# A change to a kernel

A Trainium2 kernel in raw Bass. Each change is traced through the code before it is run; then its result is given, and at the end why.

## The inputs

From the reference program:

~~~python
kernel_name = 'mk_cond_seq_d4_seqx_r4_7ec04a'
~~~

The reference program's inputs, by name, type and shape:

~~~text
x: float32 [4, 512, 256]
condB_gatescore: float32 [4]
itok_B_0_15: int32 [4]
itok_B_0_7: int32 [4]
itok_B_34_63: int32 [4]
fside_Bx16xSxS_0: float32 [4, 16, 512, 512]
mask_Bx1xSxS_bk0: bool [4, 1, 512, 512]
L0_cond_Wq: float32 [256, 256]
L0_cond_bq: float32 [256]
L0_cond_Wk: float32 [256, 256]
L0_cond_bk: float32 [256]
L0_cond_Wv: float32 [256, 256]
L0_cond_bv: float32 [256]
L0_cond_Wo: float32 [256, 256]
L0_cond_bo: float32 [256]
L0_cond_W1: float32 [256, 1024]
L0_cond_b1: float32 [1024]
L0_cond_W2: float32 [1024, 256]
L0_cond_b2: float32 [256]
L0_cond_gamma1: float32 [256]
L0_cond_beta1: float32 [256]
L0_cond_gamma2: float32 [256]
L0_cond_beta2: float32 [256]
L1_cond_down_W: float32 [64, 256]
L1_cond_down_b: float32 [64]
L1_cond_up_W: float32 [256, 64]
L1_cond_up_b: float32 [256]
L1_cond_expert_W: float32 [16, 64, 64]
L1_cond_expert_b: float32 [16, 64]
L1_cond_domain_emb: float32 [16, 64]
L1_cond_ln_gamma: float32 [256]
L1_cond_ln_beta: float32 [256]
L2_cond_Wi: float32 [8, 256, 1024]
L2_cond_bi: float32 [8, 1024]
L2_cond_Wo: float32 [8, 1024, 256]
L2_cond_bo: float32 [8, 256]
L2_cond_gamma: float32 [8, 256]
L2_cond_beta: float32 [8, 256]
L3_cond_W_ada: float32 [256, 512]
L3_cond_b_ada: float32 [512]
L3_cond_Wq: float32 [256, 256]
L3_cond_bq: float32 [256]
L3_cond_Wk: float32 [256, 256]
L3_cond_bk: float32 [256]
L3_cond_Wv: float32 [256, 256]
L3_cond_bv: float32 [256]
L3_cond_Wo: float32 [256, 256]
L3_cond_bo: float32 [256]
L3_cond_W1: float32 [256, 1024]
L3_cond_b1: float32 [1024]
L3_cond_W2: float32 [1024, 256]
L3_cond_b2: float32 [256]
L3_cond_g2: float32 [256]
L3_cond_beta2: float32 [256]
~~~

## The kernel

This version passes the check below. Parts that the changes do not touch are left out, as marked.

~~~python
from contextlib import ExitStack
import concourse.bass as bass
from concourse import mybir
P = 128
B, S, D, F = 4, 512, 256, 1024
H, DH = 16, 16
NT = S // P
ND = D // P
NF = F // P
A = 64
E16, E8 = 16, 8
GH = 4
HH = H // 2
UNITS = H * NT
QUADS = UNITS // GH
BATCH = 4 * GH
BATCHES = UNITS // BATCH
PT_RING = 8
ROW_RING = 32
BIAS_RING = 6
# ... lines 21 to 35 left out
PI_LIMIT = 3.1415925
ROUND = 12582912.0
RSQRT_MAGIC = 1597463007.0
# ... lines 39 to 44 stand in the diff
BIAS_AT = 3
VEC_LAG = 3
SUM_AT = 17
# ... lines 48 to 52 left out
SLOTS = 4
RSQRT_STEPS = 4 + 3 * 3
def at(tick, engine, step, *args):
    EVENTS.append((tick, engine, step, args))
# ... lines 57 to 89 left out
def plan_ffn(t, s, f):
    for j, (dt, da) in enumerate(zip((0, 0, 1, 3, 4, 5, 7, 8), (1, 1, 1, 5, 5, 5, 8, 8))):
        at(t + dt, "pe", "hidden", s, f, j)
        at(t + da, "a", "gelu", s, f, j)
    for i in range(NT):
# ... lines 95 to 100 stand in the diff
        at(t + i + 1, "v", "residual", s, l, i)
def qkv0(t, s):
    plan_turn(t, s, 0)
# ... lines 104 to 125 left out
def block3(t, s):
# ... lines 127 to 129 left out
def norm(k):
    return lambda t, s: plan_norm(t, s, k)
STACKS_AT = [(-6, 5)] + [(-28, 4)] * 2 + [(-7, 4)] + [(-28, 4)] * 3 + [(-7, 4)]
BESIDE = [
    [(0, norm(0), 1), (6, qkv0, 1), (24, norm(0), 2)],
    [(11, qkv0, 2), (12, norm(1), 0), (23, block0, 0), (48, norm(3), 0), (55, block2, 0), (72, norm(4), 0)],
    [(21, block0, 1), (15, norm(1), 1), (22, norm(5), 0), (46, qkv3, 0), (47, norm(3), 1), (58, block2, 1),
     (54, norm(0), 3), (76, norm(4), 1)],
    [(15, qkv0, 3), (19, norm(1), 2), (27, block0, 2), (28, norm(5), 1), (52, norm(3), 2)],
    [(11, qkv3, 1), (12, norm(6), 0), (23, block2, 2), (40, block3, 0), (41, norm(4), 2), (48, norm(5), 2)],
# ... lines 140 to 148 stand in the diff
plan_norm(-20, 0, 0)
at(-14, "v", "setup_scale")
qkv0(-14, 0)
# ... lines 152 to 155 left out
at(22, "v", "setup_weights")
for _a, _stages in enumerate(BESIDE):
    if _a:
# ... lines 159 to 170 stand in the diff
            at(last_tick("pe", "hidden", s0, f0) + 1, "sp", "w1", s, f)
            at(last_tick("pe", "ff_out", s0, f0) + 1, "sp", "w2", s, f)
        else:
            at(0, "sp", "w1", s, f)
            at(0, "sp", "w2", s, f)
    at(1, "sp", "expert", 0)
    at(24, "sp", "rows", 0)
    at(25, "sp", "bias_first")
    for s in range(1, B):
        at(last_tick("a", "expert", s - 1) + 1, "sp", "expert", s)
# ... lines 181 to 184 left out
def dense_steps(engine):
    steps = {}
    for t, e, step, args in EVENTS:
        if e == engine:
            steps.setdefault(t, []).append((step, args))
    return steps
def order(engine, step, key):
    found = sorted(((t, n, key(args)) for n, (t, e, st, args) in enumerate(EVENTS) if e == engine and st == step),
                   key=lambda x: x[:2])
    out = {}
    for _, _, k in found:
# ... lines 196 to 212 stand in the diff
        kind = "v" if e[0] == "v" else e
        cost = {"v": V_LOAD, "a": A_LOAD}.get(kind, {}).get(step, 0)
        load[kind, t] = load.get((kind, t), 0) + cost
    sides, v, a = [], 0.0, 0.0
    for U in range(ALL_UNITS):
        t = U + VEC_LAG
        n = 4 if ATTENTIONS[min(t, ALL_UNITS - 1) // UNITS][1] else (min(t, ALL_UNITS - 1) // (2 * GH) % NT + 1)
        biased = ATTENTIONS[min(t, ALL_UNITS - 1) // UNITS][1]
        v = 0.75 * v + (8 if biased else 1 + 1.4 * n) + sum(load.get(("v", t + d), 0) for d in (-1, 0)) / 2
# ... lines 222 to 236 left out
def build(nc, T, out):
    with ExitStack() as ctx:
# ... lines 239 to 242 left out
        ident = sb("ident", [P, P])
# ... lines 244 to 252 left out
        b2 = [sb(f"b2_{l}", [P, D]) for l in range(2)]
        b1 = [sb(f"b1_{l}", [P, NF]) for l in range(3)]
        norm_w = [sb(f"norm_w{l}", [P, 4]) for l in range(3)]
        w1 = sb("w1", [P, ND, F])
# ... lines 257 to 268 left out
        xy = [sb(f"xy{i}", [P, NT, D]) for i in range(B)]
        x1 = sb("x1", [P, NT, D])
        h = sb("h", [P, NT, D])
        hT = sb("hT", [P, ND, S])
# ... lines 273 to 276 left out
        gT = sb("gT", [P, NF, S])
        bias = sb("bias", [P, BIAS_RING, 2, S])
# ... lines 279 to 285 left out
        spread = sb("spread", [P, 2 * P])
        ctxn = sb("ctxn", [P, ND, S])
        parts = [gT[:, 0:6, :].rearrange("p n t -> p (n t)").bitcast(BF16)[:, 3 * S * i:3 * S * (i + 1)]
                 .rearrange("p (n t) -> p n t", t=S) for i in range(4)]
        rest = [gT[:, 6 + i, :] for i in range(2)]
        aT = gT[0:A, 0, :]
        eT = sb("eT", [A + 1, S])
        stats = sb("stats", [P, NT, 6])
# ... lines 294 to 308 left out
        bank = [ctx.enter_context(nc.psum_tensor(f"bank{i}", [P, S], F32)) for i in range(8)]
        score_bank, turn_bank, ctx_bank, dense_bank = bank[0:2], bank[2:4], bank[4], bank[5:8]
# ... lines 311 to 318 left out
        x_in = [sem(f"x_in{s}") for s in range(B)]
# ... lines 320 to 323 left out
        w1_in = sem("w1_in")
# ... lines 325 to 327 left out
        tok = [sem(f"tok{k}") for k in range(6)]
        t_psum = sem("t_psum")
        hT_a = sem("hT_a")
        hT_v = sem("hT_v")
# ... lines 332 to 350 left out
        ctx_norm = sem("ctx_norm")
        wo_psum = sem("wo_psum")
        wo_done = sem("wo_done")
        f1_psum = sem("f1_psum")
        g_done = sem("g_done")
        f2_psum = sem("f2_psum")
        ff_done = sem("ff_done")
        res_pool = sem("res_pool")
# ... lines 359 to 363 left out
        stored = sem("stored")
        ctx.enter_context(nc.allow_non_contiguous_dma(reason="vectors of a few hundred elements, features on the partitions"))
        block = ctx.enter_context(nc.Block())
        def unit(U):
# ... lines 368 to 386 stand in the diff
            _, _, _, t, _, _, hd, _ = unit(UNITS * a + n % (UNITS // 2) * 2)
            src = T["fside_Bx16xSxS_0"][ATTENTIONS[a][0], hd:hd + 3:2, t * P:(t + 1) * P, :]
            eng.dma_start(bias[:, n % BIAS_RING, :, :], src.rearrange("h p k -> p h k")).then_inc(bias_in[n % BIAS_RING], 16)
        def stack(eng, s, l, c):
            a, hs = ATT[s, l], slice(c * HH, (c + 1) * HH)
            eng.wait_ge(parts_out[2 * c], 16 * PARTS_Q * (a + 1))
            eng.wait_ge(parts_out[2 * c + 1], 16 * PARTS_K * (a + 1))
            if a:
                eng.wait_ge(s_psum, UNITS * (a - 1) + UNITS // 2 * (c + 1))
            for r, k, q0, k0 in STACK:
                rows = slice(r * DH, (r + k) * DH)
                eng.dma_start(qs[rows, hs, :],
                              q_dram[hs, q0:q0 + k].rearrange("h p d t -> (p d) h t")).then_inc(stack_in[c], 16)
                eng.dma_start(ks[rows, hs, :],
                              k_dram[hs, k0:k0 + k].rearrange("h p d t -> (p d) h t")).then_inc(stack_in[c], 16)
        @block.sync
        def _(sp):
            sp.dma_start(xy[0][:], T["x"][0].rearrange("(t p) d -> p t d", p=P)).then_inc(x_in[0], 16)
            sp.dma_start(norm_w[0][:, 0:2], T["L0_cond_gamma1"].rearrange("(c p) -> p c", p=P)).then_inc(load_a, 16)
            sp.dma_start(norm_w[0][:, 2:4], T["L0_cond_beta1"].rearrange("(c p) -> p c", p=P)).then_inc(load_a, 16)
# ... lines 407 to 413 left out
            sp.dma_start(idx[:, 0:B], T["itok_B_0_15"].unsqueeze(0)).then_inc(load_a, 16)
            sp.dma_start(idx[:, B:2 * B], T["itok_B_0_7"].unsqueeze(0)).then_inc(load_a, 16)
            for s in range(1, B):
                sp.dma_start(xy[s][:], T["x"][s].rearrange("(t p) d -> p t d", p=P)).then_inc(x_in[s], 16)
# ... lines 418 to 422 left out
            def load_w1(s, f):
                n = FFN[s, f]
                if n:
                    sp.wait_ge(f1_psum, NF * n)
                sp.dma_start(w1[:], ffn_source(s, f, 1).rearrange("(c p) n -> p c n", p=P)).then_inc(w1_in, 16)
# ... lines 428 to 432 left out
            def parts_to_dram(s, l, i):
                a, c, is_k = ATT[s, l], i // 2, i % 2
                hs = slice(c * HH, (c + 1) * HH)
                if a:
                    sp.wait_ge(stack_in[c], 96 * a)
                sp.wait_ge(lo_done, 4 * a + i + 1)
                dram, n = (k_dram, PARTS_K) if is_k else (q_dram, PARTS_Q)
# ... lines 440 to 445 stand in the diff
                    load_bias(sp, n)
            def expert(s):
# ... lines 448 to 453 left out
            def rows(s):
                if s:
                    sp.wait_ge(hT_a, TURN[s - 1, 4] + 1)
                    sp.wait_ge(hT_v, TURN[s - 1, 4] + 1)
                else:
                    sp.wait_ge(ada_out, 16)
                e8 = sp.value_load(idx[0:1, B + s:B + s + 1], min_val=0, max_val=E8 - 1)
                sp.dma_start(b1[1][:], T["L2_cond_bi"][bass.ds(e8, 1)].rearrange("a (j p) -> p (a j)", p=P)).then_inc(rows_in, 16)
                for j, name in enumerate(["L2_cond_bo", "L2_cond_gamma", "L2_cond_beta"]):
                    sp.dma_start(l2row[:, j, :], T[name][bass.ds(e8, 1)].rearrange("a d -> (a d)").partition_broadcast(P)).then_inc(rows_in, 16)
# ... lines 464 to 470 stand in the diff
                if 0 <= V < ALL_UNITS and V % 2 == 1 and V // UNITS in BIASED and bias_pair(V) + BIAS_RING < BIAS_PAIRS:
                    sp.wait_ge(pt_psum, V + 1)
# ... lines 473 to 478 stand in the diff
            def const(ins):
                n_const[0] += 1
                ins.then_inc(consts, 1)
                pool.wait_ge(consts, n_const[0])
            const(pool.memset(ident[:], 0.0))
            const(pool.affine_select(out=ident[:], in_=ident[:], compare_op=ALU.not_equal, fill=1.0, base=0,
# ... lines 485 to 528 left out
            pool.tensor_scalar(wq[1][:], wq[1][:], 0.25, None, ALU.mult).then_inc(setup_p, 1)
            pool.wait_ge(setup_p, 2)
            pool.tensor_scalar(bqk[1][:, 0:4:2], bqk[1][:, 0:4:2], 0.25, None, ALU.mult).then_inc(setup_p, 1)
# ... lines 532 to 535 left out
            def res(ins):
                pooled[0] += 1
                ins.then_inc(res_pool, 1)
            def res_landed():
                pool.wait_ge(res_pool, pooled[0])
            def res_l0(s):
                pool.wait_ge(tok[1], NT * NTH[s, 1] + NT)
# ... lines 543 to 547 left out
                res_landed()
            def res_l2(s):
                pool.wait_ge(rows_in, 16 * ROW_LOADS * (s + 1))
                pool.wait_ge(t_psum, TURN[s, 3] + 1)
                for t in range(NT):
                    res(pool.tensor_tensor(xy[s][:, t, :], xy[s][:, t, :], l2row[:, 0, :], ALU.add))
                res_landed()
            def res_l3(s):
                pool.wait_ge(tok[5], NT * NTH[s, 5] + NT)
# ... lines 557 to 562 stand in the diff
            def mask_term(m):
                pool.wait_ge(mask_in[m % 2], 16 * (m // 2 + 1))
                for keys in (slice(0, PIECE), slice(PIECE, S)):
                    pool.tensor_scalar(negmask[:, m % NT, keys], maskraw[:, m % 2, keys], NEG, None, ALU.mult).then_inc(mask_neg, 1)
                pool.wait_ge(mask_neg, 2 * (m + 1))
                if m + 2 < NT * B:
                    mask_load(m + 2)
            def mask_pair(n, t):
                pool.wait_ge(bias_in[n % BIAS_RING], 16 * (n // BIAS_RING + 1))
                for i in range(PIECES):
                    keys = slice(i % 2 * PIECE, (i % 2 + 1) * PIECE)
                    b_n = bias[:, n % BIAS_RING, i // 2, keys]
                    pool.tensor_tensor(b_n, b_n, negmask[:, t, keys], ALU.add).then_inc(masked, 1)
# ... lines 576 to 582 stand in the diff
                    _, _, c, t, e, j, _, _ = unit(V)
                    if c == 0 and e == 0 and j == 0:
                        mask_term(NT * ATTENTIONS[V // UNITS][0] + t)
                    mask_pair(bias_pair(V), t)
                for step, args in steps.get(U, []):
                    do[step](*args)
        @block.scalar
        def _(act):
# ... lines 591 to 601 left out
            def copy(U):
                a, l, c, t, e, j, hd, n = unit(U)
                act.wait_ge(pt_psum, U + 1)
                if U >= PT_RING:
                    act.wait_ge(ctx_psum, (U - PT_RING) // GH + 1)
                act.activation(pT[:, U % PT_RING, 0:n // P, :],
                               turn_bank[U % 2][:, 0:n].rearrange("p (k q) -> p k q", q=P),
                               ACT.Identity).then_inc(pt_a, 1)
            def spread_copy(p):
                act.wait_ge(spread_psum, p + 1)
                if p:
                    act.wait_ge(ctx_norm, p)
                act.activation(spread[:], ctx_bank[:, 2 * P:4 * P], ACT.Identity).then_inc(spread_done, 1)
            def feature_half(s, k):
                act.wait_ge(t_psum, TURN[s, k] + 1)
                w = {0: 0, 1: 1, 5: 2}.get(k)
                if w is None:
                    act.activation(hT[:, 0, :], dense_bank[0][:], ACT.Identity).then_inc(hT_a, 1)
# ... lines 620 to 625 stand in the diff
                if a:
                    act.wait_ge(parts_out[i], 16 * (PARTS_K if i % 2 else PARTS_Q) * a)
                act.activation(parts[i][:, 0, :], dense_bank[QK_BANK[i]][:], ACT.Identity,
                               bias=bqk[l][:, i:i + 1]).then_inc(hi_done, 1)
            def mid(s, l, i):
                act.wait_ge(rest_done, 4 * ATT[s, l] + i + 1)
                act.activation(parts[i][:, 1, :], rest[i % 2], ACT.Identity).then_inc(mid_done, 1)
            def gelu(s, f, j):
                n = FFN[s, f]
                if j == 0:
                    for i in range(4):
                        act.wait_ge(parts_out[i], 16 * (PARTS_K if i % 2 else PARTS_Q) * QKV_BEFORE[s, f])
                if f == 1 and j == 0:
                    act.wait_ge(rows_in, 16 * ROW_LOADS * (s + 1))
# ... lines 640 to 645 stand in the diff
            def expert(s):
                act.wait_ge(ad_psum, 5 * ADAPT[s] + 3)
                act.wait_ge(ad_wt, 2 * ADAPT[s] + 2)
                act.activation(eT[0:A, :], dense_bank[1][0:A, :], ACT.Identity, bias=exp_b[:, 2:3]).then_inc(ad_act, 1)
            def store(s):
                act.wait_ge(ff_done, 2 * FFN[s, 2] + 2)
                act.dma_start(out[s].rearrange("(t p) d -> p t d", p=P), xy[s][:]).then_inc(stored, 16)
            def setup_sin():
                act.wait_ge(setup_v, SETUP_ANGLES)
                act.activation(sin_t[:, 14:16, :], sin_t[:, 12:14, :], ACT.Sin).then_inc(setup_a, 1)
# ... lines 656 to 662 stand in the diff
            for U in range(FIRST, max(LAST + 1, ALL_UNITS + NORM_AT)):
                V = U - ACT_LAG
                if 0 <= V < ALL_UNITS and ON_ACT[V]:
# ... lines 666 to 670 left out
                    spread_copy(V // BATCH)
                if U == 16:
                    act.wait_ge(load_b, 16 * LOADS_B)
# ... lines 674 to 680 stand in the diff
            def step(ins):
                n_setup[0] += 1
                ins.then_inc(setup_v, 1)
# ... lines 684 to 720 left out
            def setup_weights():
# ... lines 722 to 725 left out
                step(v.tensor_copy(down_t[:], dense_bank[1][:, 0:ND * A].rearrange("p (c a) -> p c a", a=A)))
                step(v.tensor_copy(up_t[0:A, :], dense_bank[2][0:A, 0:D]))
                assert n_setup[0] == SETUP_V
            def state(s, k):
                return x1 if k == 1 else xy[s]
            def stats_of(s, k, i):
                if k == 0:
                    v.wait_ge(x_in[s], 16)
                for t in (2 * i, 2 * i + 1):
# ... lines 735 to 748 stand in the diff
                elif i == 2:
                    ins = v.tensor_scalar(bits.bitcast(I32), var.bitcast(I32), 1, None, ALU.logical_shift_right)
                elif i == 3:
                    ins = v.tensor_scalar(guess.bitcast(I32), bits.bitcast(I32), -1.0, RSQRT_MAGIC, ALU.mult, ALU.add)
                elif i % 3 == 1:
                    ins = v.tensor_tensor(sq, guess, guess, ALU.mult)
                elif i % 3 == 2:
                    ins = v.scalar_tensor_tensor(out=bits, in0=sq, scalar=-0.5, in1=var, op0=ALU.mult, op1=ALU.mult)
                else:
                    ins = v.scalar_tensor_tensor(out=guess, in0=bits, scalar=1.5, in1=guess, op0=ALU.add, op1=ALU.mult)
                if i:
                    count[0] += 1
                ins.then_inc(vec, 1)
                chain[0] = count[0]
# ... lines 763 to 765 left out
            def apply(s, k, i):
                v.wait_ge(vec, chain[0])
                if k in (0, 1, 6):
                    for t in (2 * i, 2 * i + 1):
                        v.tensor_scalar(h[:, t, :], state(s, k)[:, t, :], mv[:, t, 0:1], rstd[:, t:t + 1],
                                        ALU.subtract, ALU.mult).then_inc(tok[min(k, 5)], 1)
                else:
# ... lines 773 to 775 left out
                    for t in (2 * i, 2 * i + 1):
                        count[0] += 1
                        v.scalar_tensor_tensor(out=y[:, t, :], in0=y[:, t, :], scalar=mv[:, t, 0:1], in1=norm_rows(k)[0],
                                               op0=ALU.subtract, op1=ALU.mult).then_inc(vec, 1)
            def apply_late(s, k, i):
                y = xy[s]
                v.wait_ge(vec, count[0])
                for t in (2 * i, 2 * i + 1):
                    ins = v.scalar_tensor_tensor(out=y[:, t, :], in0=y[:, t, :], scalar=rstd[:, t:t + 1],
# ... lines 785 to 788 left out
                    else:
                        ins.then_inc(tok[3 if k == 3 else 4], 1)
                if k == 4:
                    v.wait_ge(vec, count[0])
            def feature_half(s, k):
                v.wait_ge(t_psum, TURN[s, k] + 1)
                w = {0: 0, 1: 1, 5: 2}.get(k)
                if w is None:
                    v.tensor_copy(hT[:, 1, :], dense_bank[1][:]).then_inc(hT_v, 1)
# ... lines 798 to 803 stand in the diff
                                       in1=parts[i][:, 0, :], op0=ALU.add, op1=ALU.subtract).then_inc(rest_done, 1)
            def lo(s, l, i):
                v.wait_ge(mid_done, 4 * ATT[s, l] + i + 1)
                v.tensor_tensor(parts[i][:, 2, :], rest[i % 2], parts[i][:, 1, :],
                                ALU.subtract).then_inc(lo_done, 1)
            def values_out(s, l, i):
                a = ATT[s, l]
# ... lines 811 to 813 left out
                for t in (2 * i, 2 * i + 1):
                    v.tensor_tensor(va[a % 2][:, t, :, 0:3:2, :],
                                    dense_bank[V_BANK[i]][:, (t % 2) * D:(t % 2 + 1) * D].rearrange("p (h e d) -> p h e d", e=2, d=DH),
                                    bv[l][:].rearrange("p (h e d) -> p h e d", e=2, d=DH), ALU.add).then_inc(v_done, 1)
            def pairs(psum):
                return psum[:].rearrange("p (t d) -> p t d", d=D)
            def residual(s, l, i):
                v.wait_ge(wo_psum, 2 * ATT[s, l] + i + 1)
                tt = slice(2 * i, 2 * i + 2)
                dst = xy[s] if l else x1
                link(v.tensor_tensor(dst[:, tt, :], pairs(dense_bank[i]), xy[s][:, tt, :], ALU.add))
                v.tensor_tensor(dst[:, tt, :], dst[:, tt, :], bo[l][:].unsqueeze(1).broadcast_to([P, 2, D]),
                                ALU.add).then_inc(wo_done, 1)
# ... lines 827 to 836 stand in the diff
                if f == 0:
                    for t in (2 * i, 2 * i + 1):
                        v.scalar_tensor_tensor(out=xy[s][:, t, :], in0=x1[:, t, :], scalar=gate[:, s:s + 1],
                                               in1=xy[s][:, t, :], op0=ALU.mult, op1=ALU.add).then_inc(tok[2], 1)
                        v.wait_ge(tok[2], NT * NTH[s, 2] + t + 1)
            def expert(s):
                v.wait_ge(ad_psum, 5 * ADAPT[s] + 1)
                v.tensor_copy(exp_wt[:], dense_bank[2][0:A, 0:A]).then_inc(ad_wt, 1)
                v.wait_ge(expert_in, 16 * EXPERT_LOADS * (s + 1))
                v.tensor_tensor(exp_b[:, 2:3], exp_b[:, 0:1], exp_b[:, 1:2], ALU.add).then_inc(ad_wt, 1)
            def up_add(s, i):
                v.wait_ge(ad_psum, 5 * ADAPT[s] + 4 + i)
                tt = slice(2 * i, 2 * i + 2)
                v.tensor_tensor(xy[s][:, tt, :], pairs(dense_bank[UP_BANK[i]]), xy[s][:, tt, :], ALU.add).then_inc(up_done, 1)
                v.wait_ge(up_done, 2 * ADAPT[s] + i + 1)
            def maxima(U):
# ... lines 853 to 857 left out
                else:
# ... lines 859 to 861 left out
                    v.tensor_tensor_reduce(out=prob_of(U), in0=score_bank[U % 2][:], in1=prob_of(U), scale=-1.0,
                                           scalar=3e38, op0=ALU.add, op1=ALU.min, accum_out=m).then_inc(max_done, 1)
            def copy(U):
                a, l, c, t, e, j, hd, n = unit(U)
                v.wait_ge(pt_psum, U + 1)
                if U >= PT_RING:
                    v.wait_ge(ctx_psum, (U - PT_RING) // GH + 1)
                v.tensor_copy(pT[:, U % PT_RING, 0:n // P, :],
                              turn_bank[U % 2][:, 0:n].rearrange("p (k q) -> p k q", q=P)).then_inc(pt_v, 1)
            def invert(p):
                u = BATCH * p % ROW_RING
                v.wait_ge(p_done, BATCH * (p + 1))
                link(v.reciprocal(rinv[:].rearrange("p (t j e) -> p t e j", e=2, j=GH),
                                  rsum[:, u:u + BATCH].rearrange("p (t e j) -> p t e j", e=2, j=GH)))
# ... lines 876 to 879 left out
            def normalize(p):
                a, b = divmod(p, BATCHES)
                c, t = b // 2, b % 2 * 2
# ... lines 883 to 891 stand in the diff
            small = [dense_steps(f"v{i}") for i in range(SLOTS)]
            def slot(i, U):
                for name, args in small[i].get(U, []):
                    do[name](*args)
            for U in range(FIRST, max(LAST + 1, ALL_UNITS + NORM_AT + 1)):
                slot(0, U)
# ... lines 898 to 916 left out
        def _(pe):
            def dense_banks_free(upto):
                if upto["qkv"]:
                    pe.wait_ge(v_done, 4 * upto["qkv"])
                    pe.wait_ge(rest_done, 4 * upto["qkv"])
                if upto["ffn"]:
                    pe.wait_ge(ff_done, 2 * upto["ffn"])
                if upto["out"]:
                    pe.wait_ge(wo_done, 2 * upto["out"])
                if upto["up"]:
                    pe.wait_ge(up_done, 2 * upto["up"])
                if upto["turn"]:
                    pe.wait_ge(hT_a, upto["turn"])
                    pe.wait_ge(hT_v, upto["turn"])
            issued = {"up": 0, "qkv": 0, "ffn": 0, "out": 0, "turn": 0}
            def turn_tokens(s, k):
                dense_banks_free(issued)
                src = h if k in (0, 1, 5) else xy[s]
                for t in range(NT):
                    pe.wait_ge(tok[k], NT * NTH[s, k] + t + 1)
                    for c in range(ND):
# ... lines 938 to 943 stand in the diff
            def qk(s, l, i):
                if i == 0:
                    hT_ready(s, 0 if l == 0 else 4)
# ... lines 947 to 951 left out
                if i == 2:
                    pe.wait_ge(v_done, 4 * ATT[s, l] + 2)
                if i == 3:
                    pe.wait_ge(rest_done, 4 * ATT[s, l] + 1)
                w, c0 = (wk[l] if i % 2 else wq[l]), (i // 2) * P
                for c in range(ND):
                    mm = pe.matmul(dense_bank[QK_BANK[i]][:], w[:, c, c0:c0 + P], hT[:, c, :], start=c == 0, stop=c == ND - 1)
                mm.then_inc(qk_psum, 1)
                if i == 3:
                    issued["qkv"] += 1
            def v_rows(s, l, i):
                if i:
                    pe.wait_ge(rest_done, 4 * ATT[s, l] + 2)
                for t in (2 * i, 2 * i + 1):
                    for c in range(ND):
                        mm = pe.matmul(dense_bank[V_BANK[i]][:, (t % 2) * D:(t % 2 + 1) * D], hT[:, c, t * P:(t + 1) * P],
# ... lines 968 to 974 stand in the diff
                    for c in range(ND):
# ... lines 976 to 982 stand in the diff
                if j == 0:
                    hT_ready(s, (1, 3, 5)[f])
                    pe.wait_ge(w1_in, 16 * (n + 1))
                if j >= 3:
                    pe.wait_ge(g_done, NF * n + j - 2)
                for c in range(ND):
                    mm = pe.matmul(dense_bank[FF_BANK[j]][:], w1[:, c, j * P:(j + 1) * P], hT[:, c, :],
                                   start=c == 0, stop=c == ND - 1)
                mm.then_inc(f1_psum, 1)
            def ff_out(s, f, t):
# ... lines 993 to 1006 stand in the diff
                pe.wait_ge(ff_done, 2 * FFN[s, 0] + 2)
                pe.transpose(dense_bank[2][0:A, 0:A], exp_w[:], ident[0:A, 0:A]).then_inc(ad_psum, 1)
            def down(s):
# ... lines 1010 to 1012 left out
                for c in range(ND):
                    mm = pe.matmul(dense_bank[0][0:A, :], down_t[:, c, :], hT[:, c, :], start=c == 0, stop=c == ND - 1)
                mm.then_inc(ad_psum, 1)
            def expert(s):
                pe.wait_ge(ad_act, 2 * ADAPT[s] + 1)
                pe.wait_ge(ad_wt, 2 * ADAPT[s] + 1)
                pe.matmul(dense_bank[1][0:A, :], exp_wt[:], aT, start=True, stop=True).then_inc(ad_psum, 1)
            def up(s):
                pe.wait_ge(ad_act, 2 * ADAPT[s] + 2)
                for t in range(NT):
                    mm = pe.matmul(dense_bank[UP_BANK[t // 2]][:, (t % 2) * D:(t % 2 + 1) * D], eT[:, t * P:(t + 1) * P],
                                   up_t[:], start=True, stop=True)
                    if t % 2:
                        mm.then_inc(ad_psum, 1)
                issued["up"] += 1
            def setup():
# ... lines 1029 to 1031 left out
                for c in range(ND):
                    mm = pe.matmul(dense_bank[0][0:B, :], sin_t[:, 22 + c, :], w_ada[:, c, :], start=c == 0, stop=c == ND - 1)
                mm.then_inc(setup_t, 1)
                for c in range(ND):
                    mm = pe.transpose(dense_bank[1][:, c * A:(c + 1) * A], down_raw[:, c * P:(c + 1) * P], ident[0:A, 0:A])
                mm.then_inc(setup_t, 1)
                for c in range(ND):
                    mm = pe.transpose(dense_bank[2][0:A, c * P:(c + 1) * P], up_raw[:, c, :], ident[:])
# ... lines 1040 to 1046 stand in the diff
                mm = pe.matmul(score_bank[U % 2][:, 0:n], qs[:, hd, t * P:(t + 1) * P], ks[:, hd, 0:n],
                               start=True, stop=l == 1)
                if l == 0:
                    mm = pe.matmul(score_bank[U % 2][:, n - P:n], identb[:], causal[:], start=False, stop=True)
                mm.then_inc(s_psum, 1)
# ... lines 1052 to 1055 left out
            def turn(U):
# ... lines 1057 to 1060 left out
                for k in range(n // P):
                    mm = pe.transpose(turn_bank[U % 2][:, k * P:(k + 1) * P], prob_of(U)[:, k * P:(k + 1) * P], ident[:])
                mm.then_inc(pt_psum, 1)
            def values(w):
                a, l, c, t, e, _, _, n = unit(GH * w)
                copied(GH * (w + 1))
                if w % QUADS == 0:
# ... lines 1068 to 1077 stand in the diff
            def spread_sums(p):
                pe.wait_ge(inv_done, p + 1)
                if p:
                    pe.wait_ge(spread_done, p)
                for w in range(2):
# ... lines 1083 to 1089 stand in the diff
                if U == 0:
                    pe.wait_ge(consts, CONSTS)
                if 0 <= U < ALL_UNITS:
                    scores(U)
                V = U - TURN_LAG
                if 0 <= V < ALL_UNITS:
                    turn(V)
                V = U - VALUES_AT
                if 0 <= V < ALL_UNITS and V % GH == 0:
# ... lines 1099 to 1104 left out
QK_BANK = (2, 0, 1, 2)
V_BANK = (1, 0)
FF_BANK = (2, 0, 1, 2, 0, 1, 2, 0)
FF_OUT_BANK = (1, 2)
UP_BANK = (2, 0)
# ... lines 1110 to 1124 left out
def kernel(**inputs):
# ... lines 1126 to 1131 left out
    half = D // 2
    step = np.float32(-math.log(10000.0) / (half - 1))
# ... lines 1134 to 1140 left out
~~~

## The check

Each version is built for the chip and then run in the instruction-level simulator with its race detector on. The run must end, and the outputs must be finite and agree with the reference within bounds. A version can fail by a data race, a semaphore race, a deadlock, NaN or inf, wrong values, a read of memory that it has not written, or a refusal by the build. The simulator fills memory that was never written with NaN and refuses most reads of bytes that still belong to an earlier tile.

## Change 1, to the kernel above

~~~diff
--- before.py
+++ after.py
@@ -39,6 +39,9 @@
 ATTENTIONS = [(0, 0), (1, 0), (2, 0), (0, 1), (3, 0), (1, 1), (2, 1), (3, 1)]
 ATT = {sl: a for a, sl in enumerate(ATTENTIONS)}
 ALL_UNITS = UNITS * len(ATTENTIONS)
+LAST_ATT = len(ATTENTIONS) - 1
+LAST_SEQ = ATTENTIONS[LAST_ATT][0]
+HALF = S // 2
 BIASED = {a: n for n, a in enumerate(a for a, (_, l) in enumerate(ATTENTIONS) if l == 1)}
 TURN_LAG = 2
 ACT_LAG = 3
@@ -95,6 +98,25 @@
         at(t + 9 + i, "pe", "ff_out", s, f, i)
     at(t + 11, "v", "ff_add", s, f, 0)
     at(t + 13, "v", "ff_add", s, f, 1)
+def plan_half(t, s, i):
+    at(t, "pe", "project", s, 1, i)
+    at(t + 1, "v", "residual", s, 1, i)
+    at(t + 2, "v", "stats", s, 6, i)
+    for r in range(RSQRT_STEPS):
+        at(t + 3 + r // SLOTS, f"v{r % SLOTS}", "rsqrt", s, 6, r, i)
+    at(t + 6, "v", "apply", s, 6, i)
+    at(t + 7, "p", "res_l3_half", s, i)
+    at(t + 7, "pe", "turn_half", s, i)
+    at(t + 8, "v", "feature_cols", s, i)
+    at(t + 8, "a", "feature_cols", s, i)
+    t += 10
+    for j, (dt, da) in enumerate(zip((0, 0, 1, 3, 4, 5, 7, 8), (1, 1, 1, 5, 5, 5, 8, 8))):
+        at(t + dt, "pe", "hidden_cols", s, i, j)
+        at(t + da, "a", "gelu_cols", s, i, j)
+    for x in range(2):
+        at(t + 9 + x, "pe", "ff_out", s, 2, 2 * i + x)
+    at(t + 11, "v", "ff_add", s, 2, i)
+    at(t + 12, "sp", "store_half", s, i)
 def plan_out(t, s, l):
     for i in range(2):
         at(t + i, "pe", "project", s, l, i)
@@ -140,9 +162,8 @@
     [(11, qkv3, 2), (12, norm(1), 3), (23, block0, 3), (48, norm(3), 3)],
     [(11, block2, 3), (12, norm(6), 1), (28, block3, 1), (29, norm(4), 3), (36, norm(5), 3), (45, qkv3, 3)],
     [(9, norm(6), 2), (15, block3, 2)],
-    [(9, norm(6), 3), (15, block3, 3)],
 ]
-OUTPUT_AT = [None, 8, 8, 12, 8, 8, 8, 8, 8]
+OUTPUT_AT = [None, 8, 8, 12, 8, 8, 8, 8]
 for _a, (_s, _l) in enumerate(ATTENTIONS):
     for _c, _t in enumerate(STACKS_AT[_a]):
         at(UNITS * _a + _t, "a" if _a + _c == 0 else "sp", "stack", _s, _l, _c)
@@ -159,12 +180,16 @@
         plan_out(UNITS * _a + OUTPUT_AT[_a], *ATTENTIONS[_a - 1])
     for _t, _plan, _s in _stages:
         _plan(UNITS * _a + _t, _s)
+HALF_AT = [40, 72]
+for _i, _t in enumerate(HALF_AT):
+    plan_half(UNITS * LAST_ATT + _t, LAST_SEQ, _i)
 def last_tick(engine, step, *args):
     return max(t for t, e, st, a in EVENTS if e == engine and st == step and a[:len(args)] == args)
 def first_tick(engine, step, *args):
     return min(t for t, e, st, a in EVENTS if e == engine and st == step and a[:len(args)] == args)
 def plan_loads():
-    ffns = sorted((first_tick("pe", "hidden", s, f), s, f) for s in range(B) for f in range(3))
+    ffns = sorted((first_tick("pe", "hidden_cols" if (s, f) == (LAST_SEQ, 2) else "hidden", *((s,) if (s, f) == (LAST_SEQ, 2) else (s, f))), s, f)
+                  for s in range(B) for f in range(3))
     for n, (_, s, f) in enumerate(ffns):
         if n:
             _, s0, f0 = ffns[n - 1]
@@ -196,17 +221,21 @@
         out.setdefault(k, len(out))
     return out
 TURN = order("pe", "turn_tokens", lambda a: a)
+TURN[LAST_SEQ, 5] = len(TURN)
 NTH = {(s, k): sum(1 for x in TURN if x[1] == k and TURN[x] < n) for (s, k), n in TURN.items()}
+NTH[LAST_SEQ, 5] = sum(1 for x in TURN if x[1] == 5) - 1
 FFN = order("pe", "hidden", lambda a: a[:2])
+FFN[LAST_SEQ, 2] = len(FFN)
 QKV = order("pe", "qk", lambda a: a[:2])
 OUTP = order("pe", "project", lambda a: a[:2])
 QKV_BEFORE = {sf: sum(1 for t, e, st, a in EVENTS if e == "pe" and st == "qk" and a[2] == 0 and t < t0)
               for t0, sf in sorted((t, a[:2]) for t, e, st, a in EVENTS if e == "pe" and st == "hidden" and a[2] == 0)}
+QKV_BEFORE[LAST_SEQ, 2] = len(ATTENTIONS)
 ADAPT = order("pe", "down", lambda a: a[0])
 assert QKV == ATT and OUTP == ATT and all(ADAPT[s] == s for s in range(B))
-V_LOAD = {"stats": 8, "rsqrt": 2, "apply": 9, "apply_late": 9, "feature_half": 7, "rest": 8, "lo": 8, "v": 8, "residual": 14,
+V_LOAD = {"stats": 8, "rsqrt": 2, "apply": 9, "apply_late": 9, "feature_half": 7, "feature_cols": 4, "rest": 8, "lo": 8, "v": 8, "residual": 14,
           "ff_add": 12, "expert": 3, "up_add": 7}
-A_LOAD = {"feature_half": 7, "hi": 7, "mid": 7, "gelu": 10, "down": 20, "expert": 6}
+A_LOAD = {"feature_half": 7, "feature_cols": 4, "hi": 7, "mid": 7, "gelu": 10, "gelu_cols": 8, "down": 20, "expert": 6}
 def copy_sides():
     load = {}
     for t, e, step, _ in EVENTS:
@@ -368,19 +397,25 @@
             a, u = divmod(U, UNITS)
             l = ATTENTIONS[a][1]
             c, t, e, j = u // (2 * NT * GH), u // (2 * GH) % NT, u // GH % 2, u % GH
+            if a == LAST_ATT:
+                t, c = u // (4 * GH), u // (2 * GH) % 2
             return a, l, c, t, e, j, HH * c + 2 * j + e, (t + 1) * P if l == 0 else S
         def bias_pair(U):
             return (BIASED[U // UNITS] * UNITS + U % UNITS) // 2
         def prob_of(U):
             _, l, _, _, _, _, _, n = unit(U)
             return prob[:, U % 3, 0:n] if l == 0 else bias[:, bias_pair(U) % BIAS_RING, U % 2, :]
-        def res_count(s, layer):
+        def ff_out_bank(s, f, i):
+            return 1 if (s, f) == (LAST_SEQ, 2) else FF_OUT_BANK[i]
+        def res_count(s, layer, i_half=1):
             name, n = {0: ("res_l0", 2), 2: ("res_l2", 1), 3: ("res_l3", 1)}[layer]
             total = 0
             for _, _, step, args in sorted((t, i, st, a) for i, (t, e, st, a) in enumerate(EVENTS)
                                            if e == "p" and st.startswith("res")):
-                total += NT * (2 if step == "res_l0" else 1)
+                total += {"res_l0": 2 * NT, "res_l3_half": NT // 2}.get(step, NT)
                 if step == name and args[0] == s:
+                    return total
+                if step == "res_l3_half" and (s, layer) == (LAST_SEQ, 3) and args[1] == i_half:
                     return total
         def load_bias(eng, n):
             a = [x for x in BIASED if BIASED[x] == n // (UNITS // 2)][0]
@@ -440,6 +475,10 @@
                 for j in range(n):
                     sp.dma_start(dram[hs, j].rearrange("h d t -> h (d t)"),
                                  parts[i][:, j % 3, :]).then_inc(parts_out[i], 16)
+            def store_half(s, i):
+                sp.wait_ge(ff_done, 2 * FFN[s, 2] + i + 1)
+                tt = slice(2 * i, 2 * i + 2)
+                sp.dma_start(out[s].rearrange("(t p) d -> p t d", p=P)[:, tt, :], xy[s][:, tt, :]).then_inc(stored, 16)
             def bias_first():
                 sp.wait_ge(setup_v, SETUP_V)
                 for n in range(BIAS_RING):
@@ -464,7 +503,7 @@
                 sp.dma_start(ada[:], ada_dram[s].partition_broadcast(P)).then_inc(rows_in, 16)
             steps = dense_steps("sp")
             do = {"parts": parts_to_dram, "stack": lambda s, l, c: stack(sp, s, l, c), "w1": load_w1, "w2": load_w2,
-                  "expert": expert, "rows": rows, "bias_first": bias_first}
+                  "expert": expert, "rows": rows, "store_half": store_half, "bias_first": bias_first}
             sp.wait_ge(load_a, 16 * LOADS_A)
             for U in range(FIRST, LAST + 1):
                 V = U - BIAS_AT
@@ -473,6 +512,7 @@
                     load_bias(sp, bias_pair(V) + BIAS_RING)
                 for step, args in steps.get(U, []):
                     do[step](*args)
+            sp.wait_ge(stored, 16 * (B + 1))
         @block.gpsimd
         def _(pool):
             n_const = [0]
@@ -557,6 +597,11 @@
                 for t in range(NT):
                     res(pool.tensor_tensor(xy[s][:, t, :], xy[s][:, t, :], b2[1][:], ALU.add))
                 res_landed()
+            def res_l3_half(s, i):
+                pool.wait_ge(tok[5], NT * NTH[s, 5] + 2 * (i + 1))
+                for t in (2 * i, 2 * i + 1):
+                    res(pool.tensor_tensor(xy[s][:, t, :], xy[s][:, t, :], b2[1][:], ALU.add))
+                res_landed()
             def mask_load(m):
                 pool.dma_start(maskraw[:, m % 2, :],
                                T["mask_Bx1xSxS_bk0"][m // NT, 0, m % NT * P:(m % NT + 1) * P, :]).then_inc(mask_in[m % 2], 16)
@@ -576,7 +621,7 @@
                 pool.wait_ge(masked, PIECES * (n + 1))
             for m in range(2):
                 mask_load(m)
-            steps, do = dense_steps("p"), {"res_l0": res_l0, "res_l2": res_l2, "res_l3": res_l3}
+            steps, do = dense_steps("p"), {"res_l0": res_l0, "res_l2": res_l2, "res_l3": res_l3, "res_l3_half": res_l3_half}
             for U in range(FIRST, LAST + 1):
                 V = U + MASK_AHEAD
                 if 0 <= V < ALL_UNITS and V // UNITS in BIASED and V % 2 == 0:
@@ -620,6 +665,11 @@
                 else:
                     act.activation(hT[:, 0, :], dense_bank[0][:], ACT.Identity, scale=norm_w[w][:, 0:1],
                                    bias=norm_w[w][:, 2:3]).then_inc(hT_a, 1)
+            def feature_cols(s, i):
+                cols = slice(HALF * i, HALF * (i + 1))
+                act.wait_ge(t_psum, TURN[s, 5] + 1 + i)
+                act.activation(hT[:, 0, cols], dense_bank[0][:, cols], ACT.Identity, scale=norm_w[2][:, 0:1],
+                               bias=norm_w[2][:, 2:3]).then_inc(hT_a, 1)
             def hi(s, l, i):
                 a = ATT[s, l]
                 act.wait_ge(qk_psum, 4 * a + i + 1)
@@ -640,6 +690,11 @@
                 act.wait_ge(f1_psum, NF * n + j + 1)
                 act.activation(gT[:, j, :], dense_bank[FF_BANK[j]][:], ACT.Gelu_apprx_sigmoid if f == 2 else ACT.Gelu,
                                bias=b1[f][:, j:j + 1]).then_inc(g_done, 1)
+            def gelu_cols(s, i, j):
+                n, cols = FFN[s, 2], slice(HALF * i, HALF * (i + 1))
+                act.wait_ge(f1_psum, NF * (n + i) + j + 1)
+                act.activation(gT[:, j, cols], dense_bank[FF_BANK[j]][:, cols], ACT.Gelu_apprx_sigmoid,
+                               bias=b1[2][:, j:j + 1]).then_inc(g_done, 1)
             def down(s):
                 act.wait_ge(ad_psum, 5 * ADAPT[s] + 2)
                 act.activation(aT, dense_bank[0][0:A, :], ACT.Gelu, bias=down_b[:]).then_inc(ad_act, 1)
@@ -656,7 +711,7 @@
                 act.wait_ge(setup_a, 1)
                 act.activation(sin_t[:, 16:18, :], sin_t[:, 14:16, :], ACT.Exp, scale=-1.0).then_inc(setup_a, 1)
             steps = dense_steps("a")
-            do = {"feature_half": feature_half, "stack": lambda s, l, c: stack(act, s, l, c), "hi": hi, "mid": mid, "gelu": gelu, "down": down, "expert": expert,
+            do = {"feature_half": feature_half, "feature_cols": feature_cols, "gelu_cols": gelu_cols, "stack": lambda s, l, c: stack(act, s, l, c), "hi": hi, "mid": mid, "gelu": gelu, "down": down, "expert": expert,
                   "store": store, "setup_sin": setup_sin}
             act.wait_ge(load_a, 16 * LOADS_A)
             act.wait_ge(setup_v, SETUP_SCALE)
@@ -674,7 +729,6 @@
                     act.wait_ge(setup_p, 3)
                 for step, args in steps.get(U, []):
                     do[step](*args)
-            act.wait_ge(stored, 16 * B)
         @block.vector
         def _(v):
             n_setup = [0]
@@ -735,14 +789,15 @@
                     count[0] += 1
                     v.bn_stats(stats[:, t, :], state(s, k)[:, t, :]).then_inc(vec, 1)
             chain = [0]
-            def rsqrt(s, k, i):
+            def rsqrt(s, k, i, half=None):
                 var, bits, guess, sq = nwt[:, 0, :], nwt[:, 1, :], rstd[:], nwt[:, 2, :]
                 v.wait_ge(vec, chain[0] if i else count[0])
                 if i == 0:
-                    for t in range(NT):
+                    tiles = range(NT) if half is None else range(2 * half, 2 * half + 2)
+                    for t in tiles:
                         count[0] += 1
                         ins = v.bn_aggr(mv[:, t, :], stats[:, t, :])
-                        if t < NT - 1:
+                        if t < tiles[-1]:
                             ins.then_inc(vec, 1)
                 elif i == 1:
                     ins = v.tensor_scalar(var, mv[:, :, 1], 1e-12 if k == 4 else 1e-5, None, ALU.add)
@@ -798,6 +853,11 @@
                 else:
                     v.tensor_scalar(hT[:, 1, :], dense_bank[1][:], norm_w[w][:, 1:2], norm_w[w][:, 3:4],
                                     ALU.mult, ALU.add).then_inc(hT_v, 1)
+            def feature_cols(s, i):
+                cols = slice(HALF * i, HALF * (i + 1))
+                v.wait_ge(t_psum, TURN[s, 5] + 1 + i)
+                v.tensor_scalar(hT[:, 1, cols], dense_bank[1][:, cols], norm_w[2][:, 1:2], norm_w[2][:, 3:4],
+                                ALU.mult, ALU.add).then_inc(hT_v, 1)
             def rest_of(s, l, i):
                 v.wait_ge(hi_done, 4 * ATT[s, l] + i + 1)
                 v.scalar_tensor_tensor(out=rest[i % 2], in0=dense_bank[QK_BANK[i]][:], scalar=bqk[l][:, i:i + 1],
@@ -827,10 +887,10 @@
                 v.wait_ge(wo_done, 2 * ATT[s, l] + i + 1)
             def ff_add(s, f, i):
                 n, tt = FFN[s, f], slice(2 * i, 2 * i + 2)
-                if i == 0:
-                    v.wait_ge(res_pool, res_count(s, (0, 2, 3)[f]))
+                if i == 0 or (s, f) == (LAST_SEQ, 2):
+                    v.wait_ge(res_pool, res_count(s, (0, 2, 3)[f], i))
                 v.wait_ge(f2_psum, 2 * n + i + 1)
-                psum = pairs(dense_bank[FF_OUT_BANK[i]])
+                psum = pairs(dense_bank[ff_out_bank(s, f, i)])
                 dst = xy[s] if f else x1
                 v.tensor_tensor(dst[:, tt, :], psum, dst[:, tt, :], ALU.add).then_inc(ff_done, 1)
                 v.wait_ge(ff_done, 2 * n + i + 1)
@@ -883,9 +943,13 @@
                 if b == 0 and a:
                     v.wait_ge(wo_psum, 2 * a)
                 v.wait_ge(spread_done, p + 1)
-                v.tensor_tensor(ctxn[:, c, t * P:(t + 2) * P], ctx_bank[:, 0:2 * P], spread[:], ALU.mult).then_inc(ctx_norm, 1)
+                if a == LAST_ATT:
+                    v.tensor_tensor(ctxn[:, :, b * P:(b + 1) * P], ctx_bank[:, 0:2 * P].rearrange("p (c q) -> p c q", q=P),
+                                    spread[:].rearrange("p (c q) -> p c q", q=P), ALU.mult).then_inc(ctx_norm, 1)
+                else:
+                    v.tensor_tensor(ctxn[:, c, t * P:(t + 2) * P], ctx_bank[:, 0:2 * P], spread[:], ALU.mult).then_inc(ctx_norm, 1)
             steps = dense_steps("v")
-            do = {"stats": stats_of, "rsqrt": rsqrt, "apply": apply, "apply_late": apply_late,
+            do = {"stats": stats_of, "feature_cols": feature_cols, "rsqrt": rsqrt, "apply": apply, "apply_late": apply_late,
                   "feature_half": feature_half, "rest": rest_of, "lo": lo, "v": values_out, "residual": residual,
                   "ff_add": ff_add, "expert": expert, "up_add": up_add, "setup_angles": setup_angles, "setup_scale": setup_scale,
                   "setup_silu": setup_silu, "setup_weights": setup_weights}
@@ -938,6 +1002,27 @@
                         mm = pe.transpose(dense_bank[c][:, t * P:(t + 1) * P], src[:, t, c * P:(c + 1) * P], ident[:])
                 mm.then_inc(t_psum, 1)
                 issued["turn"] += 1
+            def turn_half(s, i):
+                dense_banks_free(issued)
+                pe.wait_ge(ff_done, 2 * FFN[s, 2] + i)
+                for t in (2 * i, 2 * i + 1):
+                    pe.wait_ge(tok[5], NT * NTH[s, 5] + t + 1)
+                    for c in range(ND):
+                        mm = pe.transpose(dense_bank[c][:, t * P:(t + 1) * P], h[:, t, c * P:(c + 1) * P], ident[:])
+                mm.then_inc(t_psum, 1)
+                issued["turn"] += 1
+            def hidden_cols(s, i, j):
+                n, cols = FFN[s, 2], slice(HALF * i, HALF * (i + 1))
+                if j == 0:
+                    pe.wait_ge(hT_a, TURN[s, 5] + 1 + i)
+                    pe.wait_ge(hT_v, TURN[s, 5] + 1 + i)
+                    pe.wait_ge(w1_in, 16 * (n + 1))
+                if j >= 3:
+                    pe.wait_ge(g_done, NF * (n + i) + j - 2)
+                for c in range(ND):
+                    mm = pe.matmul(dense_bank[FF_BANK[j]][:, cols], w1[:, c, j * P:(j + 1) * P], hT[:, c, cols],
+                                   start=c == 0, stop=c == ND - 1)
+                mm.then_inc(f1_psum, 1)
             def hT_ready(s, k):
                 pe.wait_ge(hT_a, TURN[s, k] + 1)
                 pe.wait_ge(hT_v, TURN[s, k] + 1)
@@ -968,7 +1053,11 @@
                                        wv[l][:, c, :], start=c == 0, stop=c == ND - 1)
                 mm.then_inc(v_psum, 1)
             def project(s, l, i):
-                if i == 0:
+                if ATT[s, l] == LAST_ATT:
+                    dense_banks_free(issued)
+                    pe.wait_ge(ff_done, 2 * FFN[s, 2] + i)
+                    pe.wait_ge(ctx_norm, BATCHES * LAST_ATT + 2 * (i + 1))
+                elif i == 0:
                     dense_banks_free(issued)
                     pe.wait_ge(ctx_norm, BATCHES * (ATT[s, l] + 1))
                 for t in (2 * i, 2 * i + 1):
@@ -976,7 +1065,7 @@
                         mm = pe.matmul(dense_bank[i][:, (t % 2) * D:(t % 2 + 1) * D], ctxn[:, c, t * P:(t + 1) * P],
                                        wo[l][:, c, :], start=c == 0, stop=c == ND - 1)
                 mm.then_inc(wo_psum, 1)
-                if i == 1:
+                if i == 1 and ATT[s, l] != LAST_ATT:
                     issued["out"] += 1
             def hidden(s, f, j):
                 n = FFN[s, f]
@@ -993,14 +1082,15 @@
                 n = FFN[s, f]
                 if t == 0:
                     pe.wait_ge(w2_in, 16 * (n + 1))
+                done = NF * (n + 1) if (s, f) == (LAST_SEQ, 2) and t == 2 else NF * n
                 for j in range(NF):
-                    if t == 0 and j in (0, 6, 7):
-                        pe.wait_ge(g_done, NF * n + max(6, j + 1))
-                    mm = pe.matmul(dense_bank[FF_OUT_BANK[t // 2]][:, (t % 2) * D:(t % 2 + 1) * D],
+                    if (t == 0 or done > NF * n) and j in (0, 6, 7):
+                        pe.wait_ge(g_done, done + max(6, j + 1))
+                    mm = pe.matmul(dense_bank[ff_out_bank(s, f, t // 2)][:, (t % 2) * D:(t % 2 + 1) * D],
                                    gT[:, j, t * P:(t + 1) * P], w2[:, j, :], start=j == 0, stop=j == NF - 1)
                 if t % 2:
                     mm.then_inc(f2_psum, 1)
-                if t == NT - 1:
+                if t == NT - 1 and (s, f) != (LAST_SEQ, 2):
                     issued["ffn"] += 1
             def turn_expert(s):
                 pe.wait_ge(expert_in, 16 * EXPERT_LOADS * (s + 1))
@@ -1040,7 +1130,7 @@
                 mm.then_inc(setup_t, 1)
             def scores(U):
                 a, l, c, t, e, j, hd, n = unit(U)
-                if U % (UNITS // 2) == 0:
+                if a == LAST_ATT and U % UNITS in (0, 2 * GH) or a != LAST_ATT and U % (UNITS // 2) == 0:
                     pe.wait_ge(stack_in[hd // HH], 96 * (a + 1))
                 if U >= 2:
                     pe.wait_ge(p_done if unit(U - 2)[1] == 0 else max_done, U - 1)
@@ -1068,10 +1158,11 @@
                     pe.wait_ge(v_done, 4 * (a + 1))
                 if GH * w % BATCH == 0 and w:
                     pe.wait_ge(ctx_norm, GH * w // BATCH)
+                slot = c if a == LAST_ATT else t % 2
                 for k in range(n // P):
                     for j in range(GH):
                         v_h = va[a % 2][:, k, GH * c + j, :, :].rearrange("p x d -> p (x d)")[:, e * DH:e * DH + 32]
-                        mm = pe.matmul(ctx_bank[32 * j:32 * (j + 1), t % 2 * P:(t % 2 + 1) * P], v_h,
+                        mm = pe.matmul(ctx_bank[32 * j:32 * (j + 1), slot * P:(slot + 1) * P], v_h,
                                        pT[:, (GH * w + j) % PT_RING, k, :],
                                        start=e == 0 and k == 0, stop=e == 1 and k == n // P - 1)
                 mm.then_inc(ctx_psum, 1)
@@ -1083,7 +1174,7 @@
                     mm = pe.transpose(ctx_bank[:, (2 + w) * P:(3 + w) * P], rwide[:, w, :], ident[:])
                 mm.then_inc(spread_psum, 1)
             steps = dense_steps("pe")
-            do = {"turn_tokens": turn_tokens, "qk": qk, "v": v_rows, "project": project, "hidden": hidden,
+            do = {"turn_tokens": turn_tokens, "turn_half": turn_half, "hidden_cols": hidden_cols, "qk": qk, "v": v_rows, "project": project, "hidden": hidden,
                   "ff_out": ff_out, "turn_expert": turn_expert, "down": down, "expert": expert, "up": up, "setup": setup}
             pe.wait_ge(consts, 2)
             for U in range(FIRST, max(LAST + 1, ALL_UNITS + NORM_AT + 1)):
~~~

### Trace

1. The hunks in order.
 - Constants LAST_ATT=7, LAST_SEQ=3, HALF=256.
 - `plan_half` emits project, residual, stats, rsqrt, apply, bias, turn, FFN and store for two token tiles. The ninth BESIDE row and OUTPUT_AT entry go, and HALF_AT=[40,72].
 - TURN, NTH, FFN and QKV_BEFORE get hand entries for (3,5) and (3,2).
 - `unit` reorders attention 7 to t, c, e, j. `ff_out_bank` gives bank 1, and `res_count` is extended.
 - sp gets `store_half` and the final `stored` wait; pool gets `res_l3_half`.
 - act gets `feature_cols` and `gelu_cols` and loses its `stored` wait.
 - v gets a half rsqrt, `feature_cols`, an ff_add wait and a new normalize view.
 - pe gets `turn_half`, `hidden_cols`, and changes in project, ff_out, scores and values.

2. Index entries. Does anything precede (3,5) or (3,2) wrongly? Block3 of sequence 2 starts at 448+15, while half 0 turns at 448+47 and its hidden starts at 498, so both keys are last. FFN[3,2]=11, NTH[3,5]=3 and TURN[3,5]=N, the number of earlier turns. OUTP: project (3,1) first occurs at 488, after (2,1) at 456, so the assertion holds. `plan_loads` sorts (3,2) last and never uses it as a predecessor.

3. Unit order. For u=0..7 c=0, for u=8..15 c=1, both t=0; the last batch u=48..63 has t=3. Does the bias stream follow? `load_bias` takes t and hd from `unit`, and a pair is j, j+1 with equal e, so `hd:hd+3:2` fits. `mask_term` fires at u=0,16,32,48 with m=12..15, still ascending and once per tile, and pool has finished attention 6's pairs by then in its own order with `masked` waits. Consistent.

4. Scores. At u=0, hd=0 waits stack_in[0]≥96*8; at u=8, hd=8 waits stack_in[1]. Could sp be stuck before issuing stack 1? It is issued at tick 4 and needs `s_psum` ≥ 64*6+64=448, all from attention 6, and up to then sp asks `pt_psum` for V≤1, turned by PE at tick 3. No cycle.

5. Context. Batch b is one t, with c in the old t slot. `values` writes columns slot=c, e=0 then e=1 in adjacent w, so start and stop still bracket one group per slot. The Trainium skill's PSUM page says a first_mm clears bits over the whole bank in its quadrants; the other slot's group is finished when the next opens, so cleared bits lose nothing. `invert` reshapes 16 units as (t e j), here (c e j), matching the order; `rwide` is filled in left-out lines but feeds two planes w=0,1. Normalize writes `ctxn[:, :, b*P:(b+1)*P]` from "(c q)": shapes [128,2,128] on all three, one PSUM input. The b==0 wait `wo_psum` ≥14 protects attention 6's ctxn. Project i waits ctx_norm 28+2(i+1): 30 covers tiles 0,1, 32 covers 2,3. Batch 3 is written while project 0 reads other columns.

6. Can project at tick 40 block its own normalize? Units end at 31, so the gap to 40 is the gap from 64 to 72 of the ordinary OUTPUT_AT=8. The lag lines are partly left out, but the printed alignment is the same.

7. Norm by halves. Residual is at t+1 and stats at t+2; step 0 aggregates two tiles, the last carrying its increment through the common tail: two counts, two increments. Step 1 reads all four `mv` columns. Are tiles 2,3 unwritten for half 0? Earlier norms filled all four, and half 1 recomputes tiles 0,1 from held values. Step 12 falls on v0 at t+6; `slot(0, U)` heads the loop, so apply at t+6 uses the final chain value. Overwriting rstd in half 1 comes after ff_add 0 waited for pool, which waited for apply's tok[5].

8. Banks, half 0. Project fills bank 0 after `dense_banks_free` and ff_done≥22. `issued["out"]` is no longer raised; does the turn overwrite bank 0 under the residual? `turn_half` waits tok[5]≥13, 14, which follow residual and its wo_done wait on v. Transposes use columns 0:256 of banks 0 and 1. Hidden j=0 goes to bank 2 after hT_a, hT_v ≥N+1, so bank 0 at j=1 is read out. j=3 waits g_done≥89, j=7 waits 93: each bank's previous gelu. ff_out t=0 goes to bank 1 after 88+6=94, which frees j=5's bank; j=6 waits 95, j=7 waits 96. t=1 raises f2_psum to 23.

9. Half 1. Project uses bank 1, which ff_add 0 was reading; the wait ff_done≥22+1 closes it. Turn waits 15, 16 on tok[5]; columns 256:512. Hidden waits N+2, f1_psum counts from 96, g_done at j=3 is 97. ff_out t=2 has done=96, so waits 102, 103, 104; t=3 needs none after it on the in-order PE. f2_psum reaches 24.

10. gT aliases `parts`, and `gelu_cols` drops the parts_out waits. Is a parts DMA still reading? qkv3 for sequence 3 is at attention 6 tick 45, before hidden (2,2), so gelu (2,2) already waited on act with count 8. No later qkv exists. PE readers of gT are ordered through f1_psum, since the TensorE page has matmuls complete in program order. hT is overwritten only after t_psum, which follows hidden (2,2).

11. Pool. `res_l3_half` waits 12+2(i+1), two tiles, two increments. `res_count` adds 2 per half and returns at the matching i; ff_add waits for each half. Tiles 0,1 and 2,3 stay disjoint. Pool stops at tick 47 for v's tick 46, having masked units ahead of that; no loop.

12. Stores. Three full ones plus two halves give 80 = 16*(B+1). sp waits for the full total, so no partial count can satisfy it. Half 0 waits ff_done≥23 and reads tiles 0,1 only, while v later writes 2,3. At sp tick 62 the remaining biases are already issued, since the ring runs 12 units ahead.

13. The riskiest access is project 1 into bank 1 under ff_add 0, closed by `pe.wait_ge(ff_done, 2 * FFN[s, 2] + i)`. No open fault remains in the printed lines; the residue is left-out scheduling lines. The forecast is that the version passes.

Verdict before the run: it passes the check (chance of passing: 86 in 100).

### Result

The version passed the check.

## Why change 1 passed

A near version failed with a data race:

~~~text
PsumBankConflict: PSUM bank conflict (core 0): Activation READ(bank7) and the earlier PE WRITE(bank7) both use PSUM bank 7, partitions 0-31, and nothing orders them: the earlier instruction is PE instruction #5164 and engine Activation is only synchronized with PE instructions through #5156.
Prior Instruction I-16522 :  PE Matmult out=[dt.float32@bank7_set:[[512, 128], [1, 256]]] in=[dt.float32@w2_set+1280:[[2048, 128], [1, 256]], dt.float32@gT_set+2816:[[4096, 128], [1, 128]]] start_tensor_calc=False stop_tensor_calc=False tile_size=(128, 128) tile_position=(0, 0) 
[cut]
~~~

From that version to this one:

~~~diff
--- before.py
+++ after.py
@@ -406,4 +406,6 @@
             _, l, _, _, _, _, _, n = unit(U)
             return prob[:, U % 3, 0:n] if l == 0 else bias[:, bias_pair(U) % BIAS_RING, U % 2, :]
+        def ff_out_bank(s, f, i):
+            return 1 if (s, f) == (LAST_SEQ, 2) else FF_OUT_BANK[i]
         def res_count(s, layer, i_half=1):
             name, n = {0: ("res_l0", 2), 2: ("res_l2", 1), 3: ("res_l3", 1)}[layer]
@@ -889,5 +891,5 @@
                     v.wait_ge(res_pool, res_count(s, (0, 2, 3)[f], i))
                 v.wait_ge(f2_psum, 2 * n + i + 1)
-                psum = pairs(dense_bank[FF_OUT_BANK[i]])
+                psum = pairs(dense_bank[ff_out_bank(s, f, i)])
                 dst = xy[s] if f else x1
                 v.tensor_tensor(dst[:, tt, :], psum, dst[:, tt, :], ALU.add).then_inc(ff_done, 1)
@@ -1085,5 +1087,5 @@
                     if (t == 0 or done > NF * n) and j in (0, 6, 7):
                         pe.wait_ge(g_done, done + max(6, j + 1))
-                    mm = pe.matmul(dense_bank[FF_OUT_BANK[t // 2]][:, (t % 2) * D:(t % 2 + 1) * D],
+                    mm = pe.matmul(dense_bank[ff_out_bank(s, f, t // 2)][:, (t % 2) * D:(t % 2 + 1) * D],
                                    gT[:, j, t * P:(t + 1) * P], w2[:, j, :], start=j == 0, stop=j == NF - 1)
                 if t % 2:
~~~

The easiest place to break is `ff_out` for half 1. `FF_BANK = (2, 0, 1, 2, 0, 1, 2, 0)` puts hidden j=6 in `dense_bank[2]`, which is bank7. At t=2, `done` is 96 and the first wait is `g_done` ≥ 102, so gelus 0 to 5 are over while gelu 6 may still be reading bank7.

The near version wrote t=2 through `FF_OUT_BANK[t // 2]`, which is bank 2. Its message names PE writing bank7 from `w2_set+1280` and `gT_set+2816`. Those are j=5 (5·256) and j=5, t=2 (5·512+256), a matmul issued under the 102 wait only. The Activation read is gelu 6: of the gelus that read bank7 (0, 3 and 6), the 102 wait covers the first two. The two touch different columns, but the message counts the whole bank, as does the PSUM page of the Trainium skill.

`return 1 if (s, f) == (LAST_SEQ, 2) else FF_OUT_BANK[i]` moves the write to bank 1, whose last hidden reader is gelu 5, and 102 covers exactly that. `ff_add` reads through the same function. Bank 1 is then shared by both halves, and project's `pe.wait_ge(ff_done, 2 * FFN[s, 2] + i)` (23) frees it. In an ordinary FFN, bank 2 is safe because t=0 has already waited for all eight gelus before t=2.

The trace in hindsight. Steps 8 and 9 decided it: ff_out in bank 1 after 94, "which frees j=5's bank", and 102, 103, 104 for half 1. Step 13 ranked project 1 as riskiest; the near run shows the tighter place was the bank of half 1's ff_out.

Step 5 is false in "Batch 3 is written while project 0 reads other columns". The vector queue runs residual 0 at tick 41, which waits for project 0's `wo_psum`, and batch 3 needs unit 63, so project 0 has ended by then.

Step 6 (lag lines) and step 10 (timing inside qkv3 and block3) leaned on left-out lines. The pass shows no deadlock or race there in the simulator; a chip was not run.

To carry over. When a feed-forward is split into halves, give each half's output a bank whose last hidden chunk is covered by a gelu wait before the first write to it, by whole bank and not by columns. A wait once made for all chunks before the second bank was used may now come after that bank's first write.
